# A change to a kernel

A Trainium2 kernel in Tile for eight cores. Each change is traced through the code before it is run; then its result is given, and at the end why.

## The inputs

From the reference program:

~~~python
kernel_name = 'mk_conv_preact_d2_conv_nchw512_e6a6fe'
~~~

The reference program's inputs, by name, type and shape, before any split over the cores:

~~~text
x: bfloat16 [16, 512, 64, 64]
L0_conv_K_w: bfloat16 [49, 512]
L0_conv_K_b: bfloat16 [49]
L0_conv_conv0_w: bfloat16 [512, 512]
L0_conv_conv0_b: bfloat16 [512]
L0_conv_ln_w: bfloat16 [512, 7, 7]
L0_conv_ln_b: bfloat16 [512, 7, 7]
L0_conv_conv1_w: bfloat16 [512, 512]
L0_conv_conv1_b: bfloat16 [512]
L1_conv_WA: bfloat16 [128, 512]
L1_conv_bA: bfloat16 [128]
L1_conv_WB: bfloat16 [128, 512]
L1_conv_bB: bfloat16 [128]
L1_conv_WV: bfloat16 [128, 512]
L1_conv_bV: bfloat16 [128]
L1_conv_WR: bfloat16 [512, 128]
L1_conv_bR: bfloat16 [512]
~~~

## The kernel

This version passes the check below.

~~~python
import numpy as np
from concourse import bass, mybir
from concourse.replica_groups import get_cc_xor_peer_info
F32 = mybir.dt.float32
BF = mybir.dt.bfloat16
ALU = mybir.AluOpType
ACTF = mybir.ActivationFunctionType
AX = mybir.AxisListType
N_CORES = 8
NB = 2
CB = 4
HW = 4096
KK = 49
def input_shard_spec():
    return {"x": (("core_a", "core_b", "hbm"), None, None, None)}
def bc(ap, *shape):
    return ap.to_broadcast(list(shape))
def kernel(tc, ins, outs):
    nc = tc.nc
    out = outs[0].rearrange("b (k p) h w -> b k p (h w)", p=128)
    xin = ins["x"].rearrange("b (k p) h w -> b k p (h w)", p=128)
    eye_np = np.eye(128, dtype=np.float32)
    grp_np = np.kron(np.eye(8), np.ones((16, 16))).astype(np.float32) / 16.0
    m8_np = np.tile(np.eye(8, dtype=np.float32), (16, 1))
    eye_d = nc.inline_tensor(eye_np, name="eyec")
    grp_d = nc.inline_tensor(grp_np, name="grpc")
    m8_d = nc.inline_tensor(m8_np, name="m8c")
    from contextlib import ExitStack
    with ExitStack() as es:
        cst = es.enter_context(tc.sbuf_pool(name="cst", bufs=1))
        big = es.enter_context(tc.sbuf_pool(name="big", bufs=1))
        wrk = es.enter_context(tc.sbuf_pool(name="wrk", bufs=2))
        ps = es.enter_context(tc.psum_pool(name="ps", bufs=1))
        dram = es.enter_context(tc.tile_pool(name="dram", bufs=1, space=bass.MemoryType.DRAM))
        es.enter_context(nc.allow_non_contiguous_dma(reason="small weight loads"))
        land = dram.tile([7, NB, CB, 128, HW], BF, name="land")
        cc = es.enter_context(tc.collective(replica_groups=[list(range(8))], shared_outs=[land[:]], sems=NB * CB))
        def ptile(shape, dt, tag, bufs):
            return ps.tile(shape, dt, name=tag, tag=tag, bufs=bufs)
        eye = cst.tile([128, 128], BF, name="eye")
        eyef = cst.tile([128, 128], F32, name="eyef")
        grp = cst.tile([128, 128], F32, name="grp")
        m8 = cst.tile([128, 8], F32, name="m8")
        grpn = cst.tile([128, 128], F32, name="grpn")
        zero = cst.tile([128, 1], BF, name="zero")
        nc.vector.memset(zero[:], 0.0)
        onesf = cst.tile([128, 128], F32, name="onesf")
        onesb = cst.tile([128, 128], BF, name="onesb")
        allf = cst.tile([128, 128], F32, name="allf")
        xs_t = [big.tile([128, CB, HW], BF, name=f"x{b}") for b in range(NB)]
        nc.sync.dma_start(out=eyef[:], in_=eye_d[:, :])
        for k in range(CB):
            nc.sync.dma_start(out=xs_t[0][:, k, :], in_=xin[0, k])
        st_a = big.tile([128, HW], BF, name="st_a", tag="cvn", bufs=2)
        st_b = big.tile([128, 8 * 7 * 64], BF, name="st_b", tag="D", bufs=2)
        kw_n = st_b[:KK, 0:512]
        w_n = [st_a[:, 2048 * i:2048 * (i + 1)].rearrange("p (o c) -> p o c", c=512) for i in range(2)]
        wabv_n = st_b[:, 512:2048].rearrange("p (i c) -> p i c", c=512)
        wr_n = st_b[:, 2048:2560].rearrange("p (o c) -> p o c", c=128)
        nc.scalar.dma_start(out=grp[:], in_=grp_d[:, :])
        nc.scalar.dma_start(out=kw_n, in_=ins["L0_conv_K_w"][:, :])
        nc.scalar.dma_start(out=m8[:], in_=m8_d[:, :])
        for i, wn in enumerate(("L0_conv_conv0_w", "L0_conv_conv1_w")):
            nc.scalar.dma_start(out=w_n[i], in_=ins[wn].rearrange("(o p) c -> p o c", p=128))
        def colvec(name):
            t = cst.tile([128, 4], BF, name=name + "_b")
            nc.scalar.dma_start(out=t[:], in_=ins[name][:].rearrange("(k p) -> p k", p=128))
            f = cst.tile([128, 4], F32, name=name + "_f")
            nc.vector.tensor_copy(f[:], t[:])
            return f
        b0 = colvec("L0_conv_conv0_b")
        b1 = colvec("L0_conv_conv1_b")
        bR = colvec("L1_conv_bR")
        lnw = cst.tile([128, 4, KK], BF, name="lnw")
        lnb = cst.tile([128, 4, KK], BF, name="lnb")
        nc.scalar.dma_start(out=lnw[:], in_=ins["L0_conv_ln_w"].rearrange("(k p) i j -> p k (i j)", p=128))
        nc.scalar.dma_start(out=lnb[:], in_=ins["L0_conv_ln_b"].rearrange("(k p) i j -> p k (i j)", p=128))
        babv = cst.tile([1, 384], BF, name="babv")
        for i, n in enumerate(("L1_conv_bA", "L1_conv_bB", "L1_conv_bV")):
            nc.scalar.dma_start(out=babv[:, i * 128:(i + 1) * 128], in_=ins[n][:].rearrange("(a m) -> a m", a=1))
        for i, wn in enumerate(("L1_conv_WA", "L1_conv_WB", "L1_conv_WV")):
            nc.scalar.dma_start(out=wabv_n[:, i], in_=ins[wn][:, :])
        nc.scalar.dma_start(out=wr_n, in_=ins["L1_conv_WR"].rearrange("(o p) c -> p o c", p=128))
        for k in range(CB):
            nc.sync.dma_start(out=xs_t[1][:, k, :], in_=xin[1, k])
        nc.vector.tensor_scalar(grpn[:], grp[:], 1.0 / HW, None, ALU.mult)
        nc.vector.tensor_copy(eye[:], eyef[:])
        nc.vector.memset(onesf[:], 1.0)
        epst = cst.tile([128, 1], F32, name="epst")
        nc.vector.memset(epst[:], 1e-5)
        nc.vector.memset(onesb[:], 1.0)
        nc.vector.memset(allf[:], 1.0 / 128.0)
        def transposed(nat, rows, cols, dst_slice):
            nblk = (cols + 127) // 128
            t = ptile([128, 4, 128], BF, "tp", 2)
            for j in range(nblk):
                nc.tensor.transpose(t[:, j, :rows], nat[:, j * 128:(j + 1) * 128], eye[:rows, :rows])
            nc.scalar.copy(dst_slice, t[:, :nblk, :rows])
        kwT = cst.tile([128, 4, KK], BF, name="kwT")
        w0T = cst.tile([128, 4, 512], BF, name="w0T")
        w1T = cst.tile([128, 4, 512], BF, name="w1T")
        wabvT = cst.tile([128, 4, 384], BF, name="wabvT")
        wrT = cst.tile([128, 512], BF, name="wrT")
        ET = mybir.EngineType
        es.enter_context(tc.manual_schedule(engines={ET.PE, ET.Activation, ET.DVE, ET.SP}))
        transposed(kw_n, KK, 512, kwT[:])
        def conv_weights():
            for i, dst in enumerate((w0T, w1T)):
                for o in range(4):
                    transposed(w_n[i][:, o], 128, 512, dst[:, :, o * 128:(o + 1) * 128])
        def late_weights():
            for i in range(3):
                transposed(wabv_n[:, i], 128, 512, wabvT[:, :, i * 128:(i + 1) * 128])
            for o in range(4):
                transposed(wr_n[:, o], 128, 128, wrT[:, o * 128:(o + 1) * 128].rearrange("p (a f) -> p a f", a=1))
        def stats_mm(t2, n, gmat):
            pst = ptile([128, 2, n], F32, "lg", 3)
            nc.tensor.matmul(pst[:].rearrange("p a n -> p (a n)"), gmat, t2.rearrange("p a n -> p (a n)"), start=True, stop=True)
            return pst
        def stats_fin(pst, n, m_out, r_out, tagp):
            nc.vector.tensor_copy(m_out, pst[:, 0])
            var = wrk.tile([128, n], F32, name=tagp + "var")
            nc.vector.tensor_tensor(var[:], m_out, m_out, ALU.mult)
            nc.vector.tensor_tensor(var[:], pst[:, 1], var[:], ALU.subtract)
            nc.vector.tensor_scalar(var[:], var[:], 0.0, None, ALU.max)
            nc.vector.tensor_scalar(var[:], var[:], 1e-5, None, ALU.add)
            I32 = mybir.dt.int32
            y = wrk.tile([128, n], F32, name=tagp + "y")
            w = wrk.tile([128, n], F32, name=tagp + "w")
            nc.vector.tensor_scalar(y[:].bitcast(I32), var[:].bitcast(I32), 1, None, ALU.arith_shift_right)
            nc.vector.tensor_scalar(y[:].bitcast(I32), y[:].bitcast(I32), -1, 0x5F3759DF, ALU.mult, ALU.add)
            for it in range(4):
                nc.vector.tensor_tensor(w[:], y[:], y[:], ALU.mult)
                nc.vector.tensor_tensor(w[:], w[:], var[:], ALU.mult)
                nc.vector.tensor_scalar(w[:], w[:], -0.5, 1.5, ALU.mult, ALU.add)
                nc.vector.tensor_tensor(r_out if it == 3 else y[:], y[:], w[:], ALU.mult)
        def moments(t2, j, mv):
            nc.vector.tensor_copy(t2[:, 0, j:j + 1], mv[:, 0:1])
            nc.vector.scalar_tensor_tensor(t2[:, 1, j:j + 1], mv[:, 0:1], mv[:, 0:1], mv[:, 1:2], ALU.mult, ALU.add)
        zrow = cst.tile([1, 98], BF, name="zrow")
        nc.vector.memset(zrow[:], 0.0)
        PW = 68
        NR = 9
        PL = NR * PW
        RUN = 8 * PW + 4
        def load(S, k):
            x, m4 = S["x"], S["m4"]
            xp = big.tile([128, 8, NR, PW], BF, name="xp", tag="xp", bufs=2)
            xr = x[:, k, :].rearrange("p (j e w) -> p e j w", e=8, w=64)
            nc.vector.tensor_copy(xp[:, 3:8, 0:8, 4:], xr[:, 0:5])
            nc.vector.tensor_copy(xp[:, 0:3, 1:9, 4:], xr[:, 5:8])
            mk = m4[:, k:k + 1]
            for dst in (xp[:, :, :, 0:4], xp[:, 0:3, 0, 4:], xp[:, 3:8, 8, 4:]):
                zb = bc(zero[:].rearrange("p (a b) -> p a b", a=1) if len(dst.shape) == 3
                        else zero[:].rearrange("p (a b c) -> p a b c", a=1, b=1), *dst.shape)
                nc.vector.tensor_scalar(dst, zb, mk, None, ALU.add)
            xpf = xp[:].rearrange("p a r w -> p (a r w)")
            xs = big.tile([128, 16 * RUN + 8], BF, name="xs", tag="xs", bufs=2)
            def parts(s0, s1):
                for s in range(s0, s1):
                    o0 = (s % 8) * PL + (s // 8) * PW
                    nc.sync.dma_start(out=xs[8 * s:8 * s + 8, :16 * RUN], in_=xpf[:, o0:o0 + RUN])
            return xs, parts
        def taps(S, k, hh):
            GS = S["GS"]
            D = big.tile([128, 8 * 7, 8, 8], BF, name="D", tag="D", bufs=2)
            src = GS[:112, (k * 16 + hh * 8) * 98:(k * 16 + hh * 8 + 8) * 98].rearrange("p (a t) -> p a t", t=14)[:, :, 0:8]
            for c in range(8):
                nc.vector.tensor_scalar(D[:112, :, c, :], src, m8[:112, c:c + 1], None, ALU.mult)
            return D
        def gn1(b, S):
            x = xs_t[b]
            S["t2"] = t2 = wrk.tile([128, 2, CB], F32, name="s1t2")
            if b == 0:
                sa = wrk.tile([128, 2, 4], F32, name="s1sa", bufs=1)
                for i in range(4):
                    for t in range(2):
                        junk = wrk.tile([128, 1024], BF, name="junk", tag="junk", bufs=2)
                        nc.scalar.activation(junk[:], x[:, 3, i * 1024:(i + 1) * 1024], (ACTF.Copy, ACTF.Square)[t],
                                             accum_out=sa[:, t, i:i + 1])
            for k in range(3 if b == 0 else CB):
                st = wrk.tile([128, 8, 6], F32, name="s1st")
                for j in range(8):
                    nc.vector.bn_stats(st[:, j, :], x[:, k, j * 512:(j + 1) * 512])
                    yield
                mv = wrk.tile([128, 2], F32, name="s1mv")
                nc.vector.bn_aggr(mv[:], st[:].rearrange("p a b -> p (a b)"))
                moments(t2, k, mv)
            if b == 0:
                nc.vector.tensor_reduce(t2[:, :, 3], sa[:], AX.X, ALU.add)
                nc.vector.tensor_scalar(t2[:, :, 3], t2[:, :, 3], 1.0 / HW, None, ALU.mult)
        def fill(g, n):
            for _ in range(n):
                next(g, None)
        def front(b, S, more=None):
            x = xs_t[b]
            S["x"] = x
            t2 = S["t2"]
            S["m4"] = m4 = wrk.tile([128, CB], F32, name="m4")
            r4 = wrk.tile([128, CB], F32, name="r4")
            kws = wrk.tile([128, CB, KK], BF, name="kws")
            gt = dram.tile([8 * 64 * 98 + 98], BF, name="gtaps", bufs=2)
            nc.sync.dma_start(out=gt[8 * 64 * 98:].rearrange("(p f) -> p f", p=1), in_=zrow[:])
            G = wrk.tile([128, CB, 7, 14], BF, name="G", bufs=1)
            nc.vector.memset(G[:, :, :, 0:7], 0.0)
            xTs = {}
            def trans(jj):
                tp = ptile([128, 2, 512], BF, "tp", 2)
                for j in range(2):
                    n0 = (jj * 2 + j) * 128
                    for k in range(CB):
                        nc.tensor.transpose(tp[:, j, k * 128:(k + 1) * 128], x[:, k, n0:n0 + 128], eye[:])
                if b == 0:
                    if jj % 8 == 0:
                        xTs["h"] = big.tile([128, 8, 2, 512], BF, name="xTw", tag="xs", bufs=2)
                    xT = xTs["h"][:, jj % 8]
                else:
                    xT = wrk.tile([128, 2, 512], BF, name="xT", tag="xT", bufs=2)[:]
                nc.scalar.copy(xT, tp[:])
                return xT
            if b == 0:
                xT_l = [trans(jj) for jj in range(4)]
            pst = stats_mm(t2[:], CB, grp[:])
            yield 0.5
            stats_fin(pst, CB, m4[:], r4[:], "s1")
            for k in range(CB):
                nc.vector.tensor_scalar(kws[:, k, :], kwT[:, k, :], r4[:, k:k + 1], None, ALU.mult)
            yield 1
            if b == 0:
                xT_l += [trans(jj) for jj in range(4, 8)]
                fill(more, 6)
            L = big.tile([128, 32, KK], F32, name="L", tag="xp", bufs=2)
            for jj in range(4):
                pk = ptile([128, 8, KK], F32, "lg", 3)
                for j in range(8):
                    n0 = (jj * 8 + j) * 128
                    for k in range(CB):
                        nc.tensor.matmul(pk[:, j, :], x[:, k, n0:n0 + 128], kws[:, k, :], start=k == 0, stop=k == 3)
                nc.scalar.copy(L[:, jj * 8:(jj + 1) * 8, :], pk[:])
                yield 0.75
            if b == 0:
                xT_l += [trans(jj) for jj in range(8, 10)]
            m1 = wrk.tile([128, KK], F32, name="m1")
            nc.vector.tensor_reduce(m1[:], L[:].rearrange("p j k -> p k j"), AX.X, ALU.max)
            yield 1.5
            if b == 0:
                xT_l += [trans(jj) for jj in range(10, 14)]
            pm = ptile([KK, 128], F32, "lg", 3)
            nc.tensor.transpose(pm[:], m1[:], eyef[:])
            m49 = wrk.tile([KK, 1], F32, name="m49")
            nc.vector.tensor_reduce(m49[:], pm[:], AX.X, ALU.max)
            dm = wrk.tile([KK, KK], F32, name="dm")
            nc.vector.tensor_scalar(dm[:], eyef[:KK, :KK], m49[:], None, ALU.mult)
            yield 1
            pb = ptile([128, KK], F32, "lg", 3)
            nc.tensor.matmul(pb[:], onesf[:KK, :], dm[:], start=True, stop=True)
            if b == 0:
                xT_l += [trans(jj) for jj in range(14, 16)]
            mb = wrk.tile([128, KK], F32, name="mb")
            nc.vector.tensor_copy(mb[:], pb[:])
            nc.vector.tensor_tensor(L[:], L[:], bc(mb[:].rearrange("p (a k) -> p a k", a=1), 128, 32, KK), ALU.subtract)
            P = wrk.tile([128, 32, KK], BF, name="P", tag="Pws", bufs=1)
            nc.scalar.activation(P[:], L[:], ACTF.Exp)
            yield 1.5
            if b == 0:
                conv_weights()
                fill(more, 14)
            acc = ptile([128, 5, KK], F32, "acc", 1)
            xT_n = None if b == 0 else trans(0)
            for jj in range(16):
                xT = xT_l[jj] if b == 0 else xT_n
                if b == 1 and jj < 15:
                    xT_n = trans(jj + 1)
                for j in range(2):
                    jt = jj * 2 + j
                    for k in range(CB):
                        nc.tensor.matmul(acc[:, k, :], xT[:, j, k * 128:(k + 1) * 128], P[:, jt, :],
                                         start=jt == 0 and k == 0, stop=jt == 31, skip_group_check=True)
                    nc.tensor.matmul(acc[:, 4, :], onesb[:], P[:, jt, :], start=False, stop=jt == 31,
                                     skip_group_check=True)
                yield 0.5
            rs = wrk.tile([128, KK], F32, name="rs")
            nc.vector.reciprocal(rs[:], acc[:, 4, :])
            fm = wrk.tile([128, CB, KK], F32, name="fm", bufs=1)
            nc.vector.tensor_tensor(fm[:], acc[:, :4, :], bc(rs[:].rearrange("p (a k) -> p a k", a=1), 128, CB, KK), ALU.mult)
            f = wrk.tile([128, CB, KK], BF, name="f", bufs=1)
            for k in range(CB):
                nc.vector.tensor_scalar(f[:, k, :], fm[:, k, :], m4[:, k:k + 1], r4[:, k:k + 1], ALU.subtract, ALU.mult)
            if b == 0:
                S["xs0"], parts = load(S, 0)
                parts(0, 14)
            yield 2
            ph = ptile([128, CB, KK], F32, "lg", 3)
            for o in range(CB):
                for k in range(CB):
                    nc.tensor.matmul(ph[:, o, :], w0T[:, k, o * 128:(o + 1) * 128], f[:, k, :], start=k == 0, stop=k == 3)
            h = wrk.tile([128, CB, KK], F32, name="h", bufs=1)
            nc.vector.tensor_tensor(h[:], ph[:], bc(b0[:].rearrange("p (k a) -> p k a", a=1), 128, CB, KK), ALU.add)
            st = wrk.tile([128, 6], F32, name="lst")
            nc.vector.bn_stats(st[:], h[:].rearrange("p a b -> p (a b)"))
            mv = wrk.tile([128, 2], F32, name="lmv")
            nc.vector.bn_aggr(mv[:], st[:])
            t2 = wrk.tile([128, 2, 1], F32, name="lt2")
            moments(t2, 0, mv)
            yield 2
            g = wrk.tile([128, 1], F32, name="lgm")
            r = wrk.tile([128, 1], F32, name="lgr")
            pst = stats_mm(t2[:], 1, allf[:])
            stats_fin(pst, 1, g[:], r[:], "l")
            nc.vector.tensor_scalar(h[:], h[:], g[:, 0:1], r[:], ALU.subtract, ALU.mult)
            nc.vector.tensor_tensor(h[:], h[:], lnw[:], ALU.mult)
            nc.vector.tensor_tensor(h[:], h[:], lnb[:], ALU.add)
            hr = wrk.tile([128, CB, KK], BF, name="hr", bufs=1)
            nc.vector.tensor_scalar(hr[:], h[:], 0.0, None, ALU.max)
            yield 2.5
            pg = ptile([128, CB, KK], F32, "lg", 3)
            for o in range(CB):
                for k in range(CB):
                    nc.tensor.matmul(pg[:, o, :], w1T[:, k, o * 128:(o + 1) * 128], hr[:, k, :], start=k == 0, stop=k == 3)
            gf = wrk.tile([128, CB, KK], F32, name="gf", bufs=1)
            nc.vector.tensor_tensor(gf[:], pg[:], bc(b1[:].rearrange("p (k a) -> p k a", a=1), 128, CB, KK), ALU.add)
            for dy in range(7):
                nc.vector.tensor_tensor(G[:, :, :, 13 - dy], gf[:, :, 7 * dy:7 * dy + 7],
                                        bc(r4[:].rearrange("p (k a) -> p k a", a=1), 128, CB, 7), ALU.mult)
            gtv = gt[:8 * 64 * 98].rearrange("(c k g t) -> c k g t", c=8, k=CB, g=16)
            for k in range(CB):
                (nc.sync, nc.gpsimd)[b].dma_start(out=gtv[:, k], in_=G[:, k].rearrange("p w t -> p (w t)"))
            S["cy"] = cy = wrk.tile([128, CB], F32, name="cy")
            nc.vector.tensor_reduce(cy[:], G[:].rearrange("p k a w -> p k (a w)"), AX.X, ALU.add)
            nc.vector.scalar_tensor_tensor(cy[:], cy[:], -1.0, m4[:], ALU.mult, ALU.mult)
            if b == 0:
                fill(more, 40)
            yield 2
            S["GS"] = GS = big.tile([128, 64 * 98], BF, name="GS")
            for s in range(14):
                o0 = 13 - s
                (nc.sync, nc.gpsimd)[b].dma_start(
                    out=GS[8 * s:8 * s + 8, :], in_=gt[o0:o0 + 8 * 64 * 98].rearrange("(c f) -> c f", c=8))
            if b == 0:
                late_weights()
            yield 1
        def finish_steps(S, k, cvn):
            x, cy, ysum, yss = S["x"], S["cy"], S["ysum"], S["yss"]
            xv = x[:, k, :].rearrange("p (r u w) -> p u r w", u=8, w=64)
            cv = cvn[:].rearrange("p (u r w) -> p u r w", u=8, w=64)
            for i in range(8):
                nc.vector.scalar_tensor_tensor(xv[:, i], cv[:, i], cy[:, k:k + 1], xv[:, i], ALU.add, ALU.add,
                                               accum_out=ysum[:, k, i:i + 1])
                if i % 2:
                    yield
                    for u in (i - 1, i):
                        junk = wrk.tile([128, 8, 64], BF, name="junk", tag="junk", bufs=2)
                        nc.scalar.activation(junk[:], xv[:, u], ACTF.Square, accum_out=yss[:, k, u:u + 1])
        def conv(SS):
            items = [(S, k) for S in SS for k in range(CB)]
            xs_n = SS[0]["xs0"]
            Dn = taps(SS[0], 0, 0)
            fin = iter(())
            yield
            for it, (S, k) in enumerate(items):
                nxt = items[it + 1] if it + 1 < len(items) else None
                xs = xs_n
                cvn = big.tile([128, HW], BF, name="cvn", tag="cvn", bufs=2)
                for G2 in range(8):
                    if G2 % 4 == 0:
                        D = Dn
                    if G2 == 0:
                        Dn = taps(S, k, 1)
                    if G2 == 1 and nxt:
                        xs_n, parts = load(*nxt)
                    if G2 >= 2:
                        next(fin, None)
                    if G2 == 6 and nxt:
                        Dn2 = taps(*nxt, 0)
                    pc = ptile([128, 512], F32, "cv", 2)
                    for w in range(7):
                        for t in range(2):
                            g = 2 * G2 + t
                            st = g * RUN + w + 1
                            nc.tensor.matmul(
                                pc[64 * t:64 * t + 64, :],
                                D[:112, (g % 8) * 7 + w].rearrange("p c u -> p (c u)"),
                                xs[:112, st:st + 8 * PW].rearrange("p (r w) -> p r w", w=PW)[:, :, :64],
                                start=w == 0, stop=w == 6, tile_position=(0, 64 * t), skip_group_check=True)
                    stg = wrk.tile([128, 512], BF, name="stg", bufs=3)
                    nc.scalar.copy(stg[:], pc[:])
                    if G2 >= 1 and nxt:
                        parts(2 * G2 - 2, 2 * G2)
                    for t in range(2):
                        g = 2 * G2 + t
                        (nc.gpsimd if it < CB else nc.sync).dma_start(out=cvn[g:128:16, :], in_=stg[64 * t:64 * t + 64, :])
                    if G2 == 7 and nxt:
                        Dn = Dn2
                    yield
                fin = finish_steps(S, k, cvn)
            drain(fin)
        brow = cst.tile([128, 384], BF, name="brow")
        nc.vector.memset(brow[:], 0.0)
        def back(b, S):
            y, ysum, yss = S["x"], S["ysum"], S["yss"]
            ws = wrk.tile([128, CB, 384], BF, name="ws", tag="Pws", bufs=1)
            nm = wrk.tile([128, CB], BF, name="nm")
            t2 = wrk.tile([128, 2, CB], F32, name="s2t2")
            nc.vector.tensor_reduce(t2[:, 0], ysum[:], AX.X, ALU.add)
            nc.vector.tensor_reduce(t2[:, 1], yss[:], AX.X, ALU.add)
            m = wrk.tile([128, CB], F32, name="s2m")
            r = wrk.tile([128, CB], F32, name="s2r")
            yield 1
            pst = stats_mm(t2[:], CB, grpn[:])
            stats_fin(pst, CB, m[:], r[:], "s2")
            nc.vector.tensor_scalar(nm[:], m[:], -1.0, None, ALU.mult)
            for k in range(CB):
                nc.vector.tensor_scalar(ws[:, k, :], wabvT[:, k, :], r[:, k:k + 1], None, ALU.mult)
            yield 1.5
            def bias_row():
                pbr = ptile([1, 384], F32, "lg", 3)
                for k in range(CB):
                    nc.tensor.matmul(pbr[:], nm[:, k:k + 1], ws[:, k, :], start=k == 0, stop=k == 3)
                nc.vector.tensor_tensor(brow[0:1, :], pbr[:], babv[:], ALU.add)
            yield 0.5
            V = big.tile([128, HW], BF, name="V", tag="xp", bufs=2)
            pgd = ptile([128, 128], F32, "acc", 1)
            st = {}
            vns = {}
            for step in range(35):
                if step < 32:
                    n0 = step * 128
                    tag, n = ("cv", 2) if b == 1 and step % 5 >= 3 else ("lg", 3)
                    pq = ptile([128, 3, 128], F32, tag, n)
                    pqf = pq[:].rearrange("p a b -> p (a b)")
                    for k in range(CB):
                        nc.tensor.matmul(pqf, y[:, k, n0:n0 + 128], ws[:, k, :], start=k == 0, stop=False)
                    if step == 0:
                        bias_row()
                    nc.tensor.matmul(pqf, onesb[:], brow[:], start=False, stop=True)
                    nmx = wrk.tile([128, 2], F32, name="nmx", bufs=4)
                    nc.vector.tensor_reduce(nmx[:], pq[:, 1:3, :], AX.X, ALU.max, negate=True)
                    eb = wrk.tile([128, 2, 128], BF, name="eb", bufs=4)
                    sm = wrk.tile([128, 2], F32, name="sm", bufs=4)
                    for t in range(2):
                        nc.scalar.activation(eb[:, t, :], pq[:, 1 + t, :], ACTF.Exp, bias=nmx[:, t:t + 1],
                                             accum_out=sm[:, t:t + 1])
                    st[step] = (pq, eb, sm)
                if 1 <= step <= 32:
                    pq, eb, sm = st[step - 1]
                    j = step - 1
                    if j % 4 == 0:
                        vns[j // 4] = wrk.tile([128, 4, 128], BF, name="vn")
                    rsm = wrk.tile([128, 2], F32, name="rsm", bufs=4)
                    nc.vector.reciprocal(rsm[:], sm[:])
                    a = wrk.tile([128, 128], BF, name="a", bufs=4)
                    if j % 2:
                        nc.scalar.activation(a[:], pq[:, 0, :], ACTF.Copy, scale=rsm[:, 0:1])
                    else:
                        nc.vector.tensor_scalar(a[:], pq[:, 0, :], rsm[:, 0:1], None, ALU.mult)
                    nc.vector.tensor_scalar(vns[j // 4][:, j % 4, :], eb[:, 1, :], rsm[:, 1:2], None, ALU.mult)
                    st[j] = (a, eb)
                if step >= 3:
                    j = step - 3
                    a, eb = st.pop(j)
                    nc.tensor.matmul(pgd[:], a[:], eb[:, 0, :], start=j == 0, stop=j == 31)
                    if j % 4 == 3:
                        tv = ptile([128, 4, 128], BF, "tp", 2)
                        vn = vns.pop(j // 4)
                        for i in range(4):
                            nc.tensor.transpose(tv[:, i, :], vn[:, i, :], eye[:])
                        nc.scalar.copy(V[:, (j // 4) * 512:(j // 4 + 1) * 512], tv[:].rearrange("p a b -> p (a b)"))
                yield 0.25
            gd = wrk.tile([128, 128], BF, name="gd", bufs=1)
            nc.vector.tensor_copy(gd[:], pgd[:])
            pm = ptile([128, 512], F32, "lg", 3)
            nc.tensor.matmul(pm[:], gd[:], wrT[:], start=True, stop=True)
            m2T = wrk.tile([128, 512], BF, name="m2T", bufs=1)
            nc.vector.tensor_copy(m2T[:], pm[:])
            for k in range(CB):
                for j in range(8):
                    tag, n = ("cv", 2) if b == 1 and j % 5 >= 3 else ("lg", 3)
                    po = ptile([128, 512], F32, tag, n)
                    sl = y[:, k, j * 512:(j + 1) * 512]
                    on_act = b == 1 and j % 2 == 1
                    nc.tensor.matmul(po[:], m2T[:, k * 128:(k + 1) * 128], V[:, j * 512:(j + 1) * 512], start=True, stop=not on_act)
                    if on_act:
                        nc.tensor.matmul(po[:], eye[:], sl, start=False, stop=True)
                        nc.scalar.activation(sl, po[:], ACTF.Identity, bias=bR[:, k:k + 1])
                    else:
                        nc.vector.scalar_tensor_tensor(sl, po[:], bR[:, k:k + 1], sl, ALU.add, ALU.add)
                    if j == 7:
                        ship(b, k, y)
                    yield 0.25
        def ship(b, k, y):
            slot = cc.sems[b * CB + k]
            for arm in tc.SwitchCoreId([mybir.EngineType.Pool], n=128):
                r = arm.logical % 8
                if r == 0:
                    base = arm.logical
                    inc = sum(bin(get_cc_xor_peer_info(base + q, q).peer_dma_mask).count("1") for q in range(1, 8))
                    nc.gpsimd.dma_start(out=out[b, k], in_=y[:, k, :])
                    if b == 0 and k == 0:
                        cc.wait_entry_barrier(synchronizes=[])
                    cc.wait_inc(slot, inc, acquire=[land[:, b, k]])
                    for q in range(1, 8):
                        n = 32 if b == 0 else 64
                        for i in range(0, 128, n):
                            nc.gpsimd.dma_start(out=out[2 * q + b, k, i:i + n], in_=land[q - 1, b, k, i:i + n])
                else:
                    pi = get_cc_xor_peer_info(arm.logical, r)
                    cc.remote_dma(land[r - 1, b, k], y[:, k, :], remote_sem=slot, pid=pi.peer_pid,
                                  routing_id=pi.peer_routing_id, dma_engine_mask=pi.peer_dma_mask)
        def drain(g):
            for _ in g:
                pass
        done = [0]
        def weave(main, aux):
            due = 0.0
            for n in main:
                due += n
                while due >= 1.0:
                    next(aux, None)
                    due -= 1.0
                    done[0] += 1
        SS = [{}, {}]
        for b in range(NB):
            SS[b]["ysum"] = wrk.tile([128, CB, 8], F32, name="ysum")
            SS[b]["yss"] = wrk.tile([128, CB, 8], F32, name="yss")
        drain(gn1(0, SS[0]))
        g1 = gn1(1, SS[1])
        next(g1)
        drain(front(0, SS[0], g1))
        cs = conv(SS)
        next(cs)
        weave(front(1, SS[1]), cs)
        fill(cs, 39 - done[0])
        weave(back(0, SS[0]), cs)
        drain(cs)
        drain(back(1, SS[1]))
~~~

## The check

Each version is built for the chip and then run in the instruction-level simulator with its race detector on. The run must end, and the outputs must be finite and agree with the reference within bounds. A version can fail by a data race, a semaphore race, a deadlock, NaN or inf, wrong values, a read of memory that it has not written, or a refusal by the build. The simulator fills memory that was never written with NaN and refuses most reads of bytes that still belong to an earlier tile. Tile gives a tile its slot at its first write; tiles of one tag take their slots in the order in which the code first writes them, while other ready work may be reordered; a deadlock over slots is found when the kernel is built.

## Change 1, to the kernel above

~~~diff
--- before.py
+++ after.py
@@ -33,8 +33,10 @@
         ps = es.enter_context(tc.psum_pool(name="ps", bufs=1))
         dram = es.enter_context(tc.tile_pool(name="dram", bufs=1, space=bass.MemoryType.DRAM))
         es.enter_context(nc.allow_non_contiguous_dma(reason="small weight loads"))
-        land = dram.tile([7, NB, CB, 128, HW], BF, name="land")
-        cc = es.enter_context(tc.collective(replica_groups=[list(range(8))], shared_outs=[land[:]], sems=NB * CB))
+        land = dram.tile([7, NB, CB, 2, 128, HW // 2], BF, name="land")
+        groups = [list(range(8))]
+        first = es.enter_context(ExitStack())
+        CC = [first.enter_context(tc.collective(replica_groups=groups, shared_outs=[land[:, 0]], sems=2 * CB, alternate_barrier_sems=True))]
         def ptile(shape, dt, tag, bufs):
             return ps.tile(shape, dt, name=tag, tag=tag, bufs=bufs)
         eye = cst.tile([128, 128], BF, name="eye")
@@ -343,14 +345,18 @@
             x, cy, ysum, yss = S["x"], S["cy"], S["ysum"], S["yss"]
             xv = x[:, k, :].rearrange("p (r u w) -> p u r w", u=8, w=64)
             cv = cvn[:].rearrange("p (u r w) -> p u r w", u=8, w=64)
-            for i in range(8):
-                nc.vector.scalar_tensor_tensor(xv[:, i], cv[:, i], cy[:, k:k + 1], xv[:, i], ALU.add, ALU.add,
-                                               accum_out=ysum[:, k, i:i + 1])
-                if i % 2:
-                    yield
-                    for u in (i - 1, i):
-                        junk = wrk.tile([128, 8, 64], BF, name="junk", tag="junk", bufs=2)
-                        nc.scalar.activation(junk[:], xv[:, u], ACTF.Square, accum_out=yss[:, k, u:u + 1])
+            def square(i):
+                for u in (2 * i, 2 * i + 1):
+                    junk = wrk.tile([128, 8, 64], BF, name="junk", tag="junk", bufs=2)
+                    nc.scalar.activation(junk[:], xv[:, u], ACTF.Square, accum_out=yss[:, k, u:u + 1])
+            for i in range(4):
+                for u in (2 * i, 2 * i + 1):
+                    nc.vector.scalar_tensor_tensor(xv[:, u], cv[:, u], cy[:, k:k + 1], xv[:, u], ALU.add, ALU.add,
+                                                   accum_out=ysum[:, k, u:u + 1])
+                if i:
+                    square(i - 1)
+                yield
+            square(3)
         def conv(SS):
             items = [(S, k) for S in SS for k in range(CB)]
             xs_n = SS[0]["xs0"]
@@ -368,8 +374,10 @@
                         Dn = taps(S, k, 1)
                     if G2 == 1 and nxt:
                         xs_n, parts = load(*nxt)
-                    if G2 >= 2:
+                    if G2 >= 2 and k > 0:
                         next(fin, None)
+                    elif G2 in (2, 3):
+                        fill(fin, 2 if G2 == 2 else 3)
                     if G2 == 6 and nxt:
                         Dn2 = taps(*nxt, 0)
                     pc = ptile([128, 512], F32, "cv", 2)
@@ -465,7 +473,7 @@
                         for i in range(4):
                             nc.tensor.transpose(tv[:, i, :], vn[:, i, :], eye[:])
                         nc.scalar.copy(V[:, (j // 4) * 512:(j // 4 + 1) * 512], tv[:].rearrange("p a b -> p (a b)"))
-                yield 0.25
+                yield 0.12
             gd = wrk.tile([128, 128], BF, name="gd", bufs=1)
             nc.vector.tensor_copy(gd[:], pgd[:])
             pm = ptile([128, 512], F32, "lg", 3)
@@ -484,27 +492,33 @@
                         nc.scalar.activation(sl, po[:], ACTF.Identity, bias=bR[:, k:k + 1])
                     else:
                         nc.vector.scalar_tensor_tensor(sl, po[:], bR[:, k:k + 1], sl, ALU.add, ALU.add)
-                    if j == 7:
-                        ship(b, k, y)
-                    yield 0.25
-        def ship(b, k, y):
-            slot = cc.sems[b * CB + k]
+                    if j % 4 == 3:
+                        ship(b, k, j // 4, y)
+                    yield 0.12
+        def ship(b, k, h, y):
+            cc = CC[b]
+            slot = cc.sems[2 * k + h]
+            cols = slice(h * (HW // 2), (h + 1) * (HW // 2))
+            def place(r):
+                if b == 1 and 2 * k + h < len(spare):
+                    return spare[2 * k + h][r - 1]
+                return land[r - 1, b, k, h]
             for arm in tc.SwitchCoreId([mybir.EngineType.Pool], n=128):
                 r = arm.logical % 8
                 if r == 0:
                     base = arm.logical
                     inc = sum(bin(get_cc_xor_peer_info(base + q, q).peer_dma_mask).count("1") for q in range(1, 8))
-                    nc.gpsimd.dma_start(out=out[b, k], in_=y[:, k, :])
-                    if b == 0 and k == 0:
+                    nc.gpsimd.dma_start(out=out[b, k][:, cols], in_=y[:, k, cols])
+                    if k == 0 and h == 0:
                         cc.wait_entry_barrier(synchronizes=[])
-                    cc.wait_inc(slot, inc, acquire=[land[:, b, k]])
+                    cc.wait_inc(slot, inc, acquire=[place(q) for q in range(1, 8)])
                     for q in range(1, 8):
-                        n = 32 if b == 0 else 64
+                        n = 32 if b == 0 else 128
                         for i in range(0, 128, n):
-                            nc.gpsimd.dma_start(out=out[2 * q + b, k, i:i + n], in_=land[q - 1, b, k, i:i + n])
+                            nc.gpsimd.dma_start(out=out[2 * q + b, k][i:i + n, cols], in_=place(q)[i:i + n])
                 else:
                     pi = get_cc_xor_peer_info(arm.logical, r)
-                    cc.remote_dma(land[r - 1, b, k], y[:, k, :], remote_sem=slot, pid=pi.peer_pid,
+                    cc.remote_dma(place(r), y[:, k, cols], remote_sem=slot, pid=pi.peer_pid,
                                   routing_id=pi.peer_routing_id, dma_engine_mask=pi.peer_dma_mask)
         def drain(g):
             for _ in g:
@@ -529,7 +543,18 @@
         cs = conv(SS)
         next(cs)
         weave(front(1, SS[1]), cs)
-        fill(cs, 39 - done[0])
+        fill(cs, 36 - done[0])
         weave(back(0, SS[0]), cs)
+        first.close()
         drain(cs)
-        drain(back(1, SS[1]))
+        H2 = HW // 2
+        spare = [[xs_t[0][:, i // 2, (i % 2) * H2:(i % 2 + 1) * H2] for i in range(7)]]
+        xa = [big.tile([128, 4, H2], BF, name=f"la{i}", tag="xs", bufs=2) for i in range(2)]
+        spare.append([xa[i // 4][:, i % 4] for i in range(7)])
+        ca = [big.tile([128, 2, H2], BF, name=f"lc{i}", tag="cvn", bufs=2) for i in range(2)]
+        ga = big.tile([128, 3, H2], BF, name="lg_s", tag="GS")
+        spare.append([ca[i // 2][:, i % 2] for i in range(4)] + [ga[:, i] for i in range(3)])
+        shared = [xs_t[0][:], land[:, 1]] + [t[:] for t in xa + ca + [ga]]
+        with tc.collective(replica_groups=groups, shared_outs=shared, sems=2 * CB, alternate_barrier_sems=True) as cc1:
+            CC.append(cc1)
+            drain(back(1, SS[1]))
~~~

### Trace

1. Hunks in order.
 - `land` becomes `[7, NB, CB, 2, 128, 2048]`. One collective with 8 sems becomes `CC[0]` over `land[:, 0]`, held by `first`, with 8 sems and `alternate_barrier_sems=True`.
 - `finish_steps` delays the ScalarE squares by one pair.
 - `conv` advances `fin` differently when `k == 0`.
 - Both yields in the loops of `back` go from 0.25 to 0.12.
 - `ship` sends halves, with slot `2 * k + h`; for b=1 the first three slots land in `spare`.
 - The tail has `fill` to 36, `first.close()`, `spare` over `xs_t[0]` and new tiles under tags `xs`, `cvn`, `GS`, and a second collective.

2. `finish_steps`, run by hand.
 - next 1: u=0,1 summed.
 - next 2: u=2,3 summed, then `square(0)`.
 - next 3: u=4,5 summed, `square(1)`.
 - next 4: u=6,7 summed, `square(2)`.
 - next 5: `square(3)`, end.

 Each `ysum[:, k, u]` and `yss[:, k, u]` is written once for u=0..7. Each square follows the DVE write of its `xv[:, u]` in program order, and Tile adds the cross-engine wait. Five advances are needed.

3. Does every `fin` get five? For k>0 the branch runs at G2=2..7, six advances. For k=0, G2=2 gives 2 and G2=3 gives 3, five in all. At item 0 `fin` is empty. At item 4 it belongs to S0, k=3. Item 7's is taken by `drain(fin)`. None is dropped when `fin` is rebound.

4. Can `back(0)` read `ysum` or `yss` before the last is written? `front(1)` yields 0.5+1+3+1.5+1+1.5+8+2+2+2.5+2+1 = 26, so `done[0]` is 26 and `fill` makes 10 more. With `next(cs)`, that is 37 advances. Advance 1 is the initial yield, 2..33 are items 0..3, and 34..37 are item 4 at G2=0..3. G2=3 is exactly where S0, k=3 is exhausted. All eight columns for all four k exist before `back(0)` reduces them; the margin is zero but sufficient.

5. Weave of `back(0)`: 3 + 35×0.12 + 32×0.12 = 11.04, so about 11 advances, reaching 48 (item 5, G2=6). Slots of tag `xp`: xp5 is loaded at advance 35. V is first written at step 6, after 3.72 has been yielded, about advance 40. xp6 comes at 43 and xp7 at 51. V takes the slot of xp4, whose last `parts` was at advance 33. xp6 takes that of xp5, whose parts end at 41 in item 4 G2=7. That overlaps xp6's load at 43 nowhere. V's last reader is at or before 48, earlier than xp7. No instruction of an in-order engine waits for a later one of its own.

6. PSUM: `back(0)` uses `lg`, `acc`, `tp`; conv uses `cv` only; `back(1)` uses `cv` after `drain(cs)`. Banks remain 2+3+1+2 = 8. The tags and their bufs are unchanged, so no new bank is shared.

7. `ship` halves. For j=3 the columns finished are 0..2047, for j=7 2048..4095, matching `cols`. Later j write the disjoint half. Shapes: `y[:, k, cols]` is [128, 2048]; `land[r - 1, b, k, h]` is [128, 2048]; `out[b, k][:, cols]` the same. Slots 0..7 fit `sems=2 * CB`, each used once per collective. The wait value remains the popcount sum over the seven senders, each of which sends one remote DMA to that slot.

8. `place` in b=1: (k0,h0) is index 0, (k0,h1) 1, (k1,h0) 2, and the rest use `land[:, 1]`.
 - spare[0]: i=0..6 gives k=0..3, halves, the last at k=3 first half; in bounds.
 - spare[1]: `xa[0]` 0..3, `xa[1]` 0..2.
 - spare[2]: `ca` 2+2, `ga` 3.

 Each has seven. `spare` is a later local of `kernel`, but `b == 1 and` shields it during `back(0)`, and it is bound before `back(1)` runs.

9. Sizes per partition: xs is 8776×2 = 17552 bytes against xa 16384; cvn 8192 against ca 8192; GS 12544 against ga 12288. With tag `GS` taken from the name, nothing grows. that default were different, `big` would go from about 163 KB to 176 KB; with constants near 20 KB and `wrk` near 30 KB the total would be over the 208 KiB usable. Whether the default tag equals the name is not printed, but a loop tile sharing a slot through its name is how `GS` itself serves both batches.

10. Who writes xa, ca and ga before they are read? No local instruction does. `land` in the passing code is likewise only named in `shared_outs`, written by peers and published by `wait_inc(..., acquire=...)`. The new tiles are all in `shared`, and `acquire=[place(q) ...]` names exactly the slices read next. The DMA out therefore reads bytes acquired.

11. Could a peer write core 0's `xs_t[0]` while core 0 still stores it? `xs_t[0][:]` is in `shared_outs` of the second collective, opened after all ships of batch 0. Its entry readiness should depend on earlier accesses to the shared tiles, among them conv's matmuls on xs, `taps` on GS and `finish_steps` on cvn, all traced by `drain(cs)`. Outside `ship`, `back(1)` touches `xs_t[1]`, `xp`, `Pws` and small tiles, none of the loaned slots. How the entry signal is built is not printed; listing the tiles is the line that closes this as far as the code shows.

12. Can the two collectives confuse semaphores? Both take 8, the first is closed before the second opens, and `alternate_barrier_sems=True` on both separates their barriers. `wait_entry_barrier` now runs at k=0, h=0 of either b, once per collective. Whether the data semaphores are recycled, and how cleared, is not shown; this remains the residual doubt.

13. Deadlock: core 0's Pool blocks in batch 0 waits for peers, whose sends depend on their own compute and core 0's first readiness, given early. Conv items 4..7 store `cvn` on `nc.sync`, so a blocked Pool does not stop them. For batch 1, peers wait for core 0's second readiness, which follows its conv and its batch 0 ships; neither depends on a batch 1 send. No cycle.

14. Remote writes into SBUF: the Trainium skill warns of a hang when they meet crossbar transposes. All transposes here are `nc.tensor.transpose`, so the condition is absent. A DMA may reach SBUF, so the operands are legal.

15. Weighing: the counts of 5 and 37 match exactly, and halves, slots and spares fit. The riskiest access is the remote write into `xs_t[0]` and the reused slots; `shared = [xs_t[0][:], land[:, 1]] + ...` closes it, with the handover between the collectives resting on unseen builder code. The forecast is a pass, with a semaphore or data race at that handover as the main alternative.

Verdict before the run: it passes the check (chance of passing: 72 in 100).

### Result

The version passed the check.

## Why change 1 passed

A near version failed with a semaphore race:

~~~text
concourse.bass_interp.WorkerRaceCondition: Worker process crashed during simulation: 3 (exit code 1), 8 (exit code 1)
[cut]
~~~

From that version to this one:

~~~diff
--- before.py
+++ after.py
@@ -37,5 +37,5 @@
         groups = [list(range(8))]
         first = es.enter_context(ExitStack())
-        CC = [first.enter_context(tc.collective(replica_groups=groups, shared_outs=[land[:, 0]], sems=2 * CB))]
+        CC = [first.enter_context(tc.collective(replica_groups=groups, shared_outs=[land[:, 0]], sems=2 * CB, alternate_barrier_sems=True))]
         def ptile(shape, dt, tag, bufs):
             return ps.tile(shape, dt, name=tag, tag=tag, bufs=bufs)
@@ -556,5 +556,5 @@
         spare.append([ca[i // 2][:, i % 2] for i in range(4)] + [ga[:, i] for i in range(3)])
         shared = [xs_t[0][:], land[:, 1]] + [t[:] for t in xa + ca + [ga]]
-        with tc.collective(replica_groups=groups, shared_outs=shared, sems=2 * CB) as cc1:
+        with tc.collective(replica_groups=groups, shared_outs=shared, sems=2 * CB, alternate_barrier_sems=True) as cc1:
             CC.append(cc1)
             drain(back(1, SS[1]))
~~~

The place most likely to break is the handover from the first collective to the second. Both use the same eight cores, and each has an entry barrier, whose signals are not in the printed lines. In the printed lines core 0 alone calls `cc.wait_entry_barrier(synchronizes=[])`, once per collective at `k == 0 and h == 0`. After batch 0 no printed line makes every peer wait for core 0 before it signals again. With one set of barrier semaphores, a fast core's signal for the second entry could meet the wait of the first.

`alternate_barrier_sems=True` on both `tc.collective` calls keeps the two entries apart. The near version lacks only that argument, in both calls, and it failed with a semaphore race reported as `WorkerRaceCondition`. The message is cut and names no pair. The detector reports a remote increment that a wait did not count when it is ordered neither after that wait nor after the increments that the wait counted. Likely the pair is a barrier increment of one collective against a wait of the other.

The rule comes from that paired run and the code. The kernel before the change opened a single collective, so it had no second entry to confuse.

The data side holds by other lines. `shared` lists every loaned tile, and `acquire=[place(q) for q in range(1, 8)]` makes core 0's later reads wait for the count.

On a chip. No chip run of this version is shown, and a pass in the simulator leaves that open.

The trace in hindsight. The forecast was right. Step 12 decided it: it named `alternate_barrier_sems=True` on both collectives as what separates their barriers, and the near version's semaphore race bears that out. Step 13 is loose where it says that Pool blocks in waits: `cc.wait_inc` as called here holds no engine, and it is the `nc.gpsimd.dma_start` reads of `place(q)` that wait for the count; the conclusion stands. The recount agrees: five advances per `fin`, 26 from `front(1)`, 37 before `back(0)`, 11.04 woven after it, seven places in each entry of `spare`. The pass settles, for the simulator, the doubts left in steps 9, 11 and 12: that the tiles fit, the readiness of the loaned tiles, and the data semaphores. It also settles the default tag of `GS`, since by step 9's sizes the kernel would not fit with another tag. Steps 9, 11 and 12 rested in part on unprinted builder code, and so did step 13 for the second readiness.

To carry over. Where one collective is split into two over the same replica group, check that the second entry barrier cannot meet the first one's semaphores; here `alternate_barrier_sems=True` on both calls was the only difference between a race and a pass.
